# A change to a kernel

A Trainium2 kernel in raw Bass. Each change is traced through the code before it is run; then its result is given, and at the end why.

## The inputs

From the reference program:

~~~python
kernel_name = 'mk_conv_seq_d2_conv_nhwc512_r4_3c9ce2'
~~~

The reference program's inputs, by name, type and shape:

~~~text
x: float32 [4, 32, 32, 128]
L0_conv_attn_mask: float32 [16, 64, 64]
L0_conv_norm1_g: float32 [128]
L0_conv_norm1_b: float32 [128]
L0_conv_qkv_w: float32 [384, 128]
L0_conv_qkv_b: float32 [384]
L0_conv_proj_w: float32 [128, 128]
L0_conv_proj_b: float32 [128]
L0_conv_norm2_g: float32 [128]
L0_conv_norm2_b: float32 [128]
L0_conv_fc1_w: float32 [1024, 128]
L0_conv_fc1_b: float32 [1024]
L0_conv_fc2_w: float32 [128, 512]
L0_conv_fc2_b: float32 [128]
L1_conv_Wq: float32 [128, 16]
L1_conv_bq: float32 [16]
L1_conv_Wk: float32 [128, 16]
L1_conv_bk: float32 [16]
L1_conv_Wv: float32 [128, 128]
L1_conv_bv: float32 [128]
L1_conv_gamma: float32 [1]
~~~

## The kernel

This version passes the check below. Parts that the changes do not touch are left out, as marked.

~~~python
from contextlib import ExitStack
import concourse.bass as bass
import numpy as np
from concourse import mybir
F32 = mybir.dt.float32
F16 = mybir.dt.float16
BF16 = mybir.dt.bfloat16
ALU = mybir.AluOpType
ACT = mybir.ActivationFunctionType
AX = mybir.AxisListType
B, H, W, DIM = 4, 32, 32, 128
WIN, SHIFT = 8, 4
HEADS, HD = 16, 8
NWIN = (H // WIN) * (W // WIN)
WTOK = WIN * WIN
PAIRS = NWIN * B // 2
TOK = B * H * W
CHUNK = 512
CHUNKS = TOK // CHUNK
# ... lines 20 to 26 left out
WSCALE = 64.0
MSCALE = 256.0
RSCALE = 1024.0
ROWS = 32
HP = HEADS // 2
MAXROW = 3 * HD
def at(start, size):
    return bass.ds(start, size)
def build(nc, t):
    ctx = ExitStack()
    with ctx:
        def sb(name, shape, dt=F32):
            return ctx.enter_context(nc.sbuf_tensor(name, shape, dt))
        def sem(name):
            return ctx.enter_context(nc.semaphore(name))
# ... lines 42 to 50 left out
        rope = sb("rope", [128, 2, 2, HD])
# ... lines 52 to 71 left out
        x_all = sb("x_all", [128, PAIRS, DIM])
        a_all = sb("a_all", [128, PAIRS, 2, HP, HD])
        ah = sb("ah", [128, 2, TPC, 128], F16)
        al = sb("al", [128, 2, TPC, 128], F16)
        a_t = sb("a_t", [128, 2, TPC, 2, 128], F16)
        xb = sb("xb", [128, 2, TPC, DIM])
        x1 = sb("x1", [128, 2, TPC, DIM])
        stats2 = sb("stats2", [128, 2, TPC, 6])
        mv2 = sb("mv2", [128, 2, TPC, 2])
        veps2 = sb("veps2", [128, 2, TPC])
        rstd2 = sb("rstd2", [128, 2, TPC])
        nmean2 = sb("nmean2", [128, 2, TPC])
        nmr2 = sb("nmr2", [128, 2, TPC])
        yn = sb("yn", [128, 2, CHUNK])
        yh = sb("yh", [128, 2, CHUNK], F16)
        yl = sb("yl", [128, 2, CHUNK], F16)
        y_t = sb("y_t", [128, 2, 2, CHUNK], F16)
        wait_here = sb("wait_here", [128, 1])
        until_mlp = ExitStack()
# ... lines 91 to 98 stand in the diff
        ps = ctx.enter_context(nc.psum_tensor("ps", [128, 8, 512], F32))
        const_loaded = sem("const_loaded")
        qkv_loaded = sem("qkv_loaded")
        mask_loaded = sem("mask_loaded")
        attn_loaded = sem("attn_loaded")
        rest_loaded = sem("rest_loaded")
        x_loaded = [sem(f"x_loaded{c}") for c in range(CHUNKS)]
        rows_set = sem("rows_set")
        v_set = sem("v_set")
        gains_ready = sem("gains_ready")
        qkv_w_scaled = sem("qkv_w_scaled")
        qkv_w_hi = sem("qkv_w_hi")
        qkv_w_lo = sem("qkv_w_lo")
        qkv_b_sum = sem("qkv_b_sum")
        qkv_b_ready = sem("qkv_b_ready")
        proj_w_scaled = sem("proj_w_scaled")
        proj_w_hi = sem("proj_w_hi")
# ... lines 116 to 119 left out
        mask_lo = sem("mask_lo")
        mask_top = sem("mask_top")
        mask_known = sem("mask_known")
        fc1_b_sum = sem("fc1_b_sum")
        fc1_b_ready = sem("fc1_b_ready")
        fc1_w_scaled = sem("fc1_w_scaled")
        fc1_w_hi = sem("fc1_w_hi")
        fc1_w_lo = sem("fc1_w_lo")
        fc2_w_ready = sem("fc2_w_ready")
        ln_stats = sem("ln_stats")
        ln_pool = sem("ln_pool")
        ln_rstd = sem("ln_rstd")
        ln_norm = sem("ln_norm")
        ln_hi = sem("ln_hi")
        ln_lo = sem("ln_lo")
        ln_turned = sem("ln_turned")
        ln_ready = sem("ln_ready")
# ... lines 137 to 144 stand in the diff
        t1_done = sem("t1_done")
        qt_ready = sem("qt_ready")
        kd_ready = sem("kd_ready")
        ka_ready = sem("ka_ready")
        s_done = sem("s_done")
        max_done = sem("max_done")
        mhi_done = sem("mhi_done")
        mlo_done = sem("mlo_done")
        t2_done = sem("t2_done")
# ... lines 154 to 161 stand in the diff
        def wait(eng, s, value):
            if not isinstance(value, int) or value > 0:
                eng.wait_ge(s, value)
        block = ctx.enter_context(nc.Block())
        REST = ((fc1_w, "fc1_w"), (fc1_b, "fc1_b"), (fc2_w, "fc2_w"), (ident, "ident"), (proj_b, "proj_b"),
                (cols, "cols"), (fg_w, "fg_w"), (fg_b, "fg_b"), (wv, "wv"))
        REST_LOADS = 16 * len(REST)
        a_hi = sem("a_hi")
        a_lo = sem("a_lo")
        a_turned = sem("a_turned")
        at_ready = sem("at_ready")
        xb_ready = sem("xb_ready")
        prj_done = sem("prj_done")
        x1_ready = sem("x1_ready")
        l2_stats = sem("l2_stats")
        l2_pool = sem("l2_pool")
        l2_rstd = sem("l2_rstd")
# ... lines 179 to 193 left out
        def in_range(c, lag):
            return not isinstance(c, int) or 0 <= c - lag < CHUNKS
        def mlp_pool(pool):
            def rstd_of(c, u):
# ... lines 198 to 200 left out
                pool.tensor_tensor(nmean2[:, u, :], mv2[:, u, :, 0], ln_const[:, 2, :], ALU.mult).then_inc(l2_pool, 1)
# ... lines 202 to 204 left out
                pool.tensor_tensor(nmr2[:, u, :], nmean2[:, u, :], rstd2[:, u, :], ALU.mult).then_inc(l2_rstd, 1)
            def low_of_a(c, u):
                pool.wait_ge(a_hi, c + 1)
                wait(pool, a_turned, c - 1)
                pool.tensor_tensor(al[:, u].rearrange("p t d -> p (t d)"),
                                   a_all[:, at(c * TPC, TPC)].rearrange("p t e h d -> p (t e h d)"),
                                   ah[:, u].rearrange("p t d -> p (t d)"), ALU.subtract).then_inc(a_lo, 1)
            def low_of_y(c, u):
                pool.wait_ge(l2_hi, c + 1)
                wait(pool, l2_turned, c - 1)
                pool.tensor_tensor(yl[:, u, :], yn[:, u, :], yh[:, u, :], ALU.subtract).then_inc(l2_lo, 1)
            def residual(c, u):
                pool.wait_ge(rest_loaded, REST_LOADS)
                wait(pool, x1_ready, c - 1)
                pool.tensor_tensor(xb[:, u], x_all[:, at(c * TPC, TPC)],
                                   proj_b[:].unsqueeze(1).broadcast_to([128, TPC, DIM]), ALU.add).then_inc(xb_ready, 1)
# ... lines 221 to 229 left out
            def early(left):
# ... lines 231 to 234 left out
                if left == 1:
                    rstd_of(0, 0)
                    pool.wait_ge(fc1_w_hi, 1)
                    pool.tensor_tensor(fc1_w16[:, 1, :], w_scaled[:], fc1_w16[:, 0, :], ALU.subtract).then_inc(fc1_w_lo, 1)
# ... lines 239 to 242 left out
            def pads():
                pool.wait_ge(xb_ready, 3)
                for k, (rows, value) in enumerate(((f_rows[64:128], 0.0), (g_rows[64:128], 0.0), (mh[:], 0.0),
                                                   (g_rows[64:65], MSCALE), (g_rows[96:97], 1.0))):
                    wait(pool, pads_set, k)
                    pool.memset(rows, value).then_inc(pads_set, 1)
                pool.wait_ge(pads_set, 5)
            return body, early, pads
        def mlp_pe(pe):
            def fc1(b, v, k):
                if k == 0:
                    pe.wait_ge(l2_ready, b + 1)
                for block_, bank, done, used in ((HBLK + k, GATE_BANK[k % 2], gate_done, silu_done),
                                                 (k, UP_BANK[k % 2], up_done, h_done)):
                    wait(pe, used, b * HBLK + k - 1)
                    for n, (ws, ys) in enumerate(((0, 0), (1, 0), (0, 1))):
# ... lines 259 to 261 left out
            def fc2(b, k):
# ... lines 263 to 265 left out
                pe.matmul(ps[:, OUT_BANK, :], fc2_ws[:, k, :], hid[:, k % 2, :], start=(k == 0), stop=False,
                          skip_group_check=True).then_inc(h_used, 1)
            def project(c, u):
                pe.wait_ge(at_ready, c + 1)
                wait(pe, x1_ready, c)
                for k in range(TPC):
                    for n, (xs, ws) in enumerate(((0, 0), (0, 1), (1, 0))):
                        last = pe.matmul(ps[:, PRJ_BANK, 128 * k:128 * k + 128], a_t[:, u, k, xs, :],
                                         proj_w16[:, ws, :], start=(k == 0 and n == 0), stop=(n == 2),
                                         skip_group_check=True)
# ... lines 276 to 279 left out
            def turn_a(u):
                out = ps[:, AT_BANK, :].bitcast(F16).rearrange("p (t s q) -> p t s q", t=TPC, s=2)
                for s, src in enumerate((ah, al)):
                    for k in range(TPC):
                        for e in range(2):
                            for r in range(2):
                                rows = slice(64 * r, 64 * r + 64)
                                last = pe.transpose(out[rows, k, s, 64 * e:64 * e + 64],
                                                    src[rows, u, k, 64 * e:64 * e + 64], ident16[rows, rows])
                last.then_inc(a_turned, 1)
            def turn_y(c, u):
# ... lines 291 to 293 left out
                for s, src in enumerate((yh, yl)):
# ... lines 295 to 297 left out
            def body(c, u):
# ... lines 299 to 314 left out
                if in_range(c, 1):
                    fc2(c - 1, HBLK - 1)
                    for k in range(TPC):
                        last = pe.matmul(ps[:, OUT_BANK, 128 * k:128 * k + 128], x1[:, v, k, :], ident[:],
                                         start=False, stop=True, skip_group_check=True)
# ... lines 320 to 336 left out
        def mlp_dve(dve):
            def hidden(b, k):
# ... lines 339 to 341 left out
                dve.scalar_tensor_tensor(out=hid[:, k % 2, :], in0=ps[:, UP_BANK[k % 2], :],
                                         scalar=fc1_bias[:, k:k + 1], in1=sg[:, k % 2, :], op0=ALU.add,
                                         op1=ALU.mult).then_inc(h_done, 1)
            def residual_sum(c, u):
# ... lines 346 to 348 left out
                dve.scalar_tensor_tensor(out=x1[:, u].rearrange("p t q -> p (t q)"), in0=ps[:, PRJ_BANK, :],
                                         scalar=1.0 / WSCALE, in1=xb[:, u].rearrange("p t q -> p (t q)"),
                                         op0=ALU.mult, op1=ALU.add).then_inc(x1_ready, 1)
# ... lines 352 to 362 left out
            def normalise(c, u):
                dve.wait_ge(l2_rstd, c + 1)
                wait(dve, l2_lo, c - 1)
                for k in range(TPC):
                    last = dve.tensor_scalar(yn[:, u, 128 * k:128 * k + 128], x1[:, u, k, :],
                                             rstd2[:, u, k:k + 1], nmr2[:, u, k:k + 1], ALU.mult, ALU.add)
# ... lines 369 to 396 left out
            def early(left):
# ... lines 398 to 402 left out
                if left == 1:
# ... lines 404 to 408 left out
                    dve.tensor_scalar(fc1_bias[:, 0:HBLK], fc1_bias[:, 0:HBLK], WSCALE, None, ALU.mult)\
# ... lines 410 to 415 left out
        def mlp_act(act):
            def gate(b, k):
                act.wait_ge(gate_done, b * HBLK + k + 1)
                wait(act, h_done, b * HBLK + k - 1)
                act.activation(sg[:, k % 2, :], ps[:, GATE_BANK[k % 2], :], ACT.Silu,
                               bias=fc1_bias[:, HBLK + k:HBLK + k + 1], scale=1.0 / WSCALE).then_inc(silu_done, 1)
            def high_of_a(c, u):
                act.wait_ge(norm_done, min(c * TPC + TPC, PAIRS) if isinstance(c, int) else PAIRS)
# ... lines 424 to 449 left out
            def early(left):
# ... lines 451 to 459 left out
                if left == 1:
                    high_of_a(1, 1)
                    high_of_y(0, 0)
                    act.activation(fc2_ws[:].rearrange("p k d -> p (k d)"), fc2_w[:].rearrange("p k d -> p (k d)"),
                                   ACT.Copy, scale=1.0 / WSCALE).then_inc(fc2_w_ready, 1)
            return body, early
        with ExitStack() as st:
            def tmp(name, shape, dt=F32):
                return st.enter_context(nc.sbuf_tensor(name, shape, dt))
            stats = tmp("stats", [128, CHUNKS, TPC, 6])
            mv = tmp("mv", [128, CHUNKS, TPC, 2])
            veps = tmp("veps", [128, CHUNKS, TPC])
            rstd = tmp("rstd", [128, CHUNKS, TPC])
            nmean = tmp("nmean", [128, CHUNKS, TPC])
            nmr = tmp("nmr", [128, CHUNKS, TPC])
            warm = tmp("warm", [128, 1])
            xn = tmp("xn", [128, 2, CHUNK])
            xh = tmp("xh", [128, 2, CHUNK], F16)
            xl = tmp("xl", [128, 2, CHUNK], F16)
            mrest = tmp("mrest", [128, 2, NWIN, WTOK])
            ta = tmp("ta", [128, 2, 2, HEADS, HD])
            tb = tmp("tb", [128, 2, 2, HEADS, HD])
            rot = tmp("rot", [128, 2, 2, HEADS, HD])
            q_t = tmp("q_t", [128, 2, 4, 128], F16)
# ... lines 484 to 491 stand in the diff
            v_ps = ps[:, T2_BANK, 256:256 + DIM]
# ... lines 493 to 500 stand in the diff
            def peeled(body, norm, low, turn, numbers):
                for n in numbers:
# ... lines 503 to 510 stand in the diff
            def first_steps(eng, body, norm=nothing, low=nothing, turn=nothing):
                peeled(body, norm, low, turn, range(FIRST, 0))
            def other_steps(eng, body, mlp_early, norm=nothing, low=nothing, turn=nothing):
                peeled(body, norm, low, turn, range(0, LOOP_FROM))
                with eng.Fori(LOOP_FROM // 2, LOOP_TO // 2) as it:
                    for u in range(2):
                        body(it * 2 + u, it, u)
                for n in range(LOOP_TO, LAST + 1):
                    body(n, n // 2, n % 2)
                    mlp_early(LAST - n)
            def steps(eng, body, mlp_early, **parts):
                first_steps(eng, body, **parts)
                other_steps(eng, body, mlp_early, **parts)
            def valid(n, lag):
                return not isinstance(n, int) or 0 <= n - lag < PAIRS
            def turned_keys(copy, u, groups):
                for j in groups:
                    rows = slice(ROWS * j, ROWS * j + ROWS)
                    last = copy(k_t[rows, u, j], t1_ps[rows, 1])
# ... lines 530 to 532 left out
            def _(sp):
                for c in range(CHUNKS):
# ... lines 535 to 538 left out
            @block.tensor
            def _(pe):
                def ln_turn(c):
                    pe.wait_ge(ln_lo, c + 1)
                    wait(pe, ln_ready, c)
                    out = ps[:, PV_BANK, :].bitcast(F16).rearrange("p (t s q) -> p t s q", s=2, t=TPC)
                    for s, src in enumerate((xh, xl)):
                        for k in range(TPC):
                            last = pe.transpose(out[:, k, s, :], src[:, c % 2, 128 * k:128 * k + 128], ident16[:])
                    last.then_inc(ln_turned, 1)
                pe.wait_ge(const_loaded, 32)
                ln_turn(0)
                pe.wait_ge(qkv_loaded, 48)
                pe.matmul(ps[0:33, S_BANK, 0:3 * DIM], g1b1[:, 1:2].broadcast_to([128, 33]), qkv_w[:], start=True,
                          stop=True).then_inc(qkv_b_sum, 1)
                ln_turn(1)
                ln_turn(2)
# ... lines 556 to 562 stand in the diff
                        pe.matmul(out, xn_all[:, at(i, 1), xs, :].rearrange("p a q -> p (a q)"),
                                  qkv_w16[:, ws, cols], start=(n == 0), stop=False, skip_group_check=True)
                    return pe.matmul(out, sel33[:], qkv_b16[:, cols], start=False, stop=True,
                                     skip_group_check=True)
                def scores(bank, left, right, w, side, parts):
                    for part in range(parts):
                        for b in range(2):
                            mm = mask16[:, part, side, at(w, 1), :].broadcast_to([128, 8, WTOK])
                            pe.matmul(ps[:, bank + b, :].rearrange("p (h k) -> p h k", h=8), identb[:], mm,
                                      start=(part == 0), stop=False, skip_group_check=True)
                    for h in range(HEADS):
                        for e in range(2):
                            last = pe.matmul(
                                ps[64 * e:64 * e + 64, bank + h // 8, WTOK * (h % 8):WTOK * (h % 8) + WTOK],
                                left(h, e), right(h, e), start=False, stop=True, skip_group_check=True)
                    return last
                def turn(out, rows):
                    for c in range(4):
                        last = pe.transpose(out[:, c, :], rows[:, 4 * c:4 * c + 4, :].rearrange("p h r -> p (h r)"),
                                            ident16[:])
                    return last
                def body(n, it, u, parts):
# ... lines 585 to 588 left out
                        return lambda h, e: k_t[:, par, h % 4, h // 4, 64 * e:64 * e + 64]
                    if valid(n, -2):
                        wait(pe, rope_done, n + 2)
                        pe.wait_ge(ln_ready, (n + 2) // TPC + 1 if isinstance(n, int) and n < LOOP_FROM else CHUNKS)
                        project(qkv_ps[:, 0:2 * DIM], n + 2, slice(0, 2 * DIM)).then_inc(qk_done, 1)
                    if valid(n, 0):
                        wait(pe, kd_ready, n + 1)
                        wait(pe, ka_ready, n + 1)
                        wait(pe, max_done, n)
                        scores(S_BANK, queries(q_t, u), keys(u), it, 0, parts).then_inc(s_done, 1)
                    if valid(n, 1):
                        wait(pe, q2_ready, n)
                        wait(pe, exp_done, n - 1)
                        scores(ST_BANK, keys(v), queries(q_t2, v), it if u else it - 1, 1, parts).then_inc(st_done, 1)
                    if valid(n, -1):
                        wait(pe, lo_done, n + 2)
                        wait(pe, kd_ready, n + 1)
# ... lines 606 to 624 stand in the diff
                        wait(pe, mlo_done, n + 1)
                        wait(pe, q2_ready, n)
                        turn(t2_ps, q_rows[:, u]).then_inc(t2_done, 1)
                first_steps(pe, lambda n, it, u: body(n, it, u, 1), turn=ln_turn)
                pe.wait_ge(mask_hi, 1)
                pe.wait_ge(mask_known, 1)
                rest = pe.value_load(mask_any[0:1, 0:1].bitcast(mybir.dt.int32))
                with pe.If(rest > 0):
                    pe.wait_ge(mask_lo, 1)
                    other_steps(pe, lambda n, it, u: body(n, it, u, 3), mlp_pe(pe)[1], turn=ln_turn)
                with pe.If(rest < 1):
                    other_steps(pe, lambda n, it, u: body(n, it, u, 1), mlp_pe(pe)[1], turn=ln_turn)
            @block.vector
            def _(dve):
                for rows in (k_t, q_rows, k_rows):
                    dve.memset(rows[:].bitcast(F32), 0.0).then_inc(rows_set, 1)
                dve.wait_ge(rows_set, 3)
# ... lines 642 to 651 left out
                def ln_norm_of(c):
# ... lines 653 to 656 left out
                    for k in range(TPC):
                        last = dve.tensor_scalar(xn[:, c % 2, 128 * k:128 * k + 128], x_all[:, TPC * c + k, :],
                                                 rstd[:, c, k:k + 1], nmr[:, c, k:k + 1], ALU.mult, ALU.add)
# ... lines 660 to 663 left out
                dve.tensor_scalar(gains[:], g1b1[:], WSCALE, None, ALU.mult).then_inc(gains_ready, 1)
# ... lines 665 to 672 left out
                dve.tensor_scalar(qkv_b16[:], b_sum[:], WSCALE, None, ALU.mult).then_inc(qkv_b_ready, 1)
                dve.wait_ge(qkv_b_ready, 2)
                dve.scalar_tensor_tensor(out=qkv_b16[32:33, :], in0=b_sum[32:33, :], scalar=WSCALE,
                                         in1=qkv_b16[32:33, :], op0=ALU.mult, op1=ALU.subtract).then_inc(qkv_b_ready, 1)
                dve.wait_ge(mask_hi, 1)
                dve.tensor_tensor(mrest[:], mask_f[:], mask16[:, 0], ALU.subtract).then_inc(mask_rest, 1)
                ln_norm_of(3)
                ln_stats_of(EARLY + 1)
                def norm(c):
                    if c == EARLY + 1:
                        dve.wait_ge(mask_mid, 1)
                        dve.tensor_reduce(mask_max[:], mask16[:, 1, 0].rearrange("p w k -> p (w k)"), AX.X, ALU.max,
                                          apply_absolute_value=True).then_inc(mask_top, 1)
                    ln_norm_of(c)
                    if c + 1 < CHUNKS:
                        ln_stats_of(c + 1)
                dve.wait_ge(attn_loaded, 16 * len(ATTN))
                def body(n, it, u):
                    v = 1 - u
                    if valid(n, -2):
                        dve.wait_ge(qk_done, n + 3)
                        wait(dve, r_done, n + 1)
                        x = qkv_ps[:, 0:2 * DIM].rearrange("p (a h d) -> p a h d", a=2, h=HEADS)
                        for dst, k in ((ta, 0), (tb, 1)):
# ... lines 697 to 710 stand in the diff
                                          AX.X, ALU.max).then_inc(max_done, 1)
                        dve.wait_ge(max_done, n + 1)
                        hi = q_rows[:, u, :, MAXROW]
                        lo = q_rows[:, u, :, MAXROW + 1]
                        dve.tensor_scalar(hi, mx[:, u, :], -1.0 / MSCALE, None, ALU.mult).then_inc(mhi_done, 1)
                        dve.wait_ge(mhi_done, n + 1)
                        dve.scalar_tensor_tensor(out=lo, in0=mx[:, u, :], scalar=-1.0 / MSCALE, in1=hi,
                                                 op0=ALU.mult, op1=ALU.subtract).then_inc(mlo_done, 1)
                    if valid(n, -1):
# ... lines 720 to 739 stand in the diff
            def _(act):
                for dst, name in ((ln_const, "ln_const"), (ident16, "ident16")):
                    act.dma_start(dst[:], t[name]).then_inc(const_loaded, 16)
                for dst, name in ((g1b1, "g1b1"), (qkv_w, "qkv_w"), (qkv_b, "qkv_b")):
                    act.dma_start(dst[:], t[name]).then_inc(qkv_loaded, 16)
                act.dma_start(mask_f[:], t["mask"]).then_inc(mask_loaded, 16)
                for dst, name in ATTN:
                    act.dma_start(dst[:], t[name]).then_inc(attn_loaded, 16)
                def copy(out, in_):
                    return act.activation(out, in_, ACT.Copy)
                def ln_hi_of(c):
                    act.wait_ge(ln_norm, c + 1)
                    if c >= 2:
                        act.wait_ge(ln_turned, c - 1)
                        act.wait_ge(ln_lo, c - 1)
                    copy(xh[:, c % 2, :], xn[:, c % 2, :]).then_inc(ln_hi, 1)
                def ln_turned_of(c):
# ... lines 757 to 765 stand in the diff
                    .then_inc(qkv_w_scaled, 1)
                act.wait_ge(qkv_w_scaled, 1)
                copy(qkv_w16[:, 0, :], w_scaled[:, 0:3 * DIM]).then_inc(qkv_w_hi, 1)
                ln_hi_of(1)
                ln_turned_of(0)
                act.wait_ge(mask_loaded, 16)
                copy(mask16[:, 0], mask_f[:]).then_inc(mask_hi, 1)
                ln_turned_of(1)
                ln_hi_of(2)
                ln_turned_of(2)
                act.wait_ge(mask_rest, 1)
                copy(mask16[:, 1], mrest[:]).then_inc(mask_mid, 1)
                ln_hi_of(3)
                act.wait_ge(attn_loaded, 16 * len(ATTN))
                act.activation(proj_ws[:], proj_w[:], ACT.Copy, scale=WSCALE).then_inc(proj_w_scaled, 1)
                act.wait_ge(proj_w_scaled, 1)
                copy(proj_w16[:, 0, :], proj_ws[:]).then_inc(proj_w_hi, 1)
                def body(n, it, u):
# ... lines 784 to 790 stand in the diff
                        act.wait_ge(qt_ready, n + 2)
                        turned_keys(copy, v, (2, 3)).then_inc(ka_ready, 1)
                    if valid(n, 0):
                        act.wait_ge(t2_done, n + 1)
                        copy(q_t2[:, u], t2_ps).then_inc(q2_ready, 1)
                    if valid(n, 1):
                        act.wait_ge(v_done, n)
# ... lines 798 to 826 stand in the diff
                    pool.tensor_tensor(veps[:, c, :], mv[:, c, :, 1], ln_const[:, 1, :], ALU.add).then_inc(ln_pool, 1)
                    pool.tensor_tensor(nmean[:, c, :], mv[:, c, :, 0], ln_const[:, 2, :], ALU.mult).then_inc(ln_pool, 1)
                    pool.wait_ge(ln_pool, 3 * c + 2)
                    pool.tensor_tensor(rstd[:, c, :], veps[:, c, :], ln_const[:, 0, :], ALU.pow).then_inc(ln_pool, 1)
                    pool.wait_ge(ln_pool, 3 * c + 3)
                    pool.tensor_tensor(nmr[:, c, :], nmean[:, c, :], rstd[:, c, :], ALU.mult).then_inc(ln_rstd, 1)
                def ln_lo_of(c):
                    pool.wait_ge(ln_hi, c + 1)
                    if c >= 2:
                        pool.wait_ge(ln_turned, c - 1)
                    pool.tensor_tensor(xl[:, c % 2, :], xn[:, c % 2, :], xh[:, c % 2, :], ALU.subtract)\
                        .then_inc(ln_lo, 1)
                ln_rstd_of(0)
                ln_rstd_of(1)
                ln_lo_of(0)
                ln_rstd_of(2)
                ln_lo_of(1)
                pool.wait_ge(qkv_w_hi, 1)
                pool.tensor_tensor(qkv_w16[:, 1, :], w_scaled[:, 0:3 * DIM], qkv_w16[:, 0, :], ALU.subtract)\
# ... lines 846 to 849 left out
                def norm(c):
# ... lines 851 to 854 left out
                    if c + 1 < CHUNKS:
                        ln_rstd_of(c + 1)
                    if c + 1 == CHUNKS:
                        pool.wait_ge(proj_w_hi, 1)
                        pool.tensor_tensor(proj_w16[:, 1, :], proj_ws[:], proj_w16[:, 0, :], ALU.subtract)\
                            .then_inc(proj_w_lo, 1)
                    if c == EARLY + 2:
                        pool.wait_ge(mask_known, 1)
                        with pool.If(pool.value_load(mask_any[0:1, 0:1].bitcast(mybir.dt.int32)) > 0):
                            pool.tensor_tensor(mask16[:, 2].rearrange("p s w k -> p (s w k)"),
                                               mrest[:].rearrange("p s w k -> p (s w k)"),
                                               mask16[:, 1].rearrange("p s w k -> p (s w k)"), ALU.subtract)\
                                .then_inc(mask_lo, 1)
                pool.wait_ge(rows_set, 4)
                def body(n, it, u):
                    v = 1 - u
                    if valid(n, -1):
                        pool.wait_ge(hi_done, n + 2)
                        pool.tensor_tensor(q_rows[:, v, :, 16:24], rot[:, v, 0], q_rows[:, v, :, 0:8], ALU.subtract)
                        pool.memset(q_rows[:, v, :, MAXROW:MAXROW + 2], 0.0)
                        pool.tensor_tensor(k_rows[:, v, :, 8:16], rot[:, v, 1], k_rows[:, v, :, 0:8], ALU.subtract)\
                            .then_inc(lo_done, 1)
                    if valid(n, -2):
                        pool.wait_ge(rope_done, n + 3)
                        wait(pool, hi_done, n + 1)
                        pool.tensor_tensor(
                            rot[:, u].rearrange("p a h (s d) -> p (a h) s d", s=2),
# ... lines 882 to 890 stand in the diff
        sg = sb("sg", [128, 2, CHUNK])
        hid = sb("hid", [128, 2, CHUNK])
        f_rows = sb("f_rows", [128, 2, NB], F16)
        g_rows = sb("g_rows", [128, 2, NB], F16)
        mh = sb("mh", [128, BT, 64], F16)
        def mlp_steps(eng, body, pads=lambda: None):
            body(1, 1)
            pads()
            with eng.Fori(1, CHUNKS // 2 - 1) as it:
                for u in range(2):
                    body(it * 2 + u, u)
            for c in range(CHUNKS - 2, CHUNKS + 2):
                body(c, c % 2)
        @block.gpsimd
        def _(pool):
            body, early, pads = mlp_pool(pool)
# ... lines 907 to 951 left out
        with ExitStack() as st:
            def tmp(name, shape, dt=F32):
                return st.enter_context(nc.sbuf_tensor(name, shape, dt))
# ... lines 955 to 976 left out
            def two(bank, rows=slice(0, 128)):
                return ps[rows, bank:bank + 2, :].rearrange("p a b -> p (a b)")
            def low_weights(eng, key):
                wait(eng, pv4_done, key - H_BUFS + 1)
                eng.tensor_tensor(el[:, key % H_BUFS, :], e4[:, key % E_BUFS, :], eh[:, key % H_BUFS, :],
                                  ALU.subtract).then_inc(el_done, 1)
# ... lines 983 to 1000 left out
            def _(pe):
                def tokens(b, first, count):
                    return x2_all[:, b].rearrange("p w q -> p (w q)")[:, first:first + count]
                def out4(b, u, m):
# ... lines 1005 to 1007 left out
                    for n, (part, weights) in enumerate(((0, eh), (1, eh), (0, el))):
                        for k in range(2):
                            last = pe.matmul(ps[:, PV4 + k, :], val[:, u, part, m, :],
                                             weights[:, (b * BT + m) % H_BUFS, 512 * k:512 * k + 512],
                                             start=(m == 0 and n == 0), stop=(m == BT - 1 and n == 2),
                                             skip_group_check=True)
# ... lines 1014 to 1020 left out
                def project_v(b):
                    for n in range(BT):
                        last = pe.matmul(ps[:, AUX + n // 4, 128 * (n % 4):128 * (n % 4) + 128],
                                         tokens(b, 128 * n, 128), wv[:], start=(n % 4 == 0), stop=True,
                                         skip_group_check=True)
                    last.then_inc(v4_done, 1)
                pe.wait_ge(x2_done, CHUNKS // 2)
                pe.wait_ge(silu_done, CHUNKS * HBLK)
                pe.wait_ge(h_done, CHUNKS * HBLK)
                project_fg(0, S4, 0, (0,))
                project_fg(1, ST4, 0, (0,))
                pe.wait_ge(x2_done, CHUNKS)
                def body(b, half, u, cur, nxt):
# ... lines 1034 to 1037 left out
                    if cur:
                        pe.wait_ge(mh_ready, b * BT + BT)
                        pe.wait_ge(sum4_done, b * BT + last_use(b, S4))
                        for n in range(BT):
                            last = pe.matmul(ps[64:128, S4 + n // 4, 128 * (n % 4):128 * (n % 4) + 128], mh[:, n, :],
                                             ident16[:], start=(n % 4 == 0), stop=True, skip_group_check=True)
# ... lines 1044 to 1055 left out
                    for n in range(BT):
# ... lines 1057 to 1080 left out
                        if cur and n == 0:
                            pe.wait_ge(rec4_done, b * 3 + 3)
                            wait(pe, div_done, b * 2)
                            for m in range(BT):
                                for k in range(2):
                                    last = pe.matmul(ps[:, PV4 + m // 4, 128 * (m % 4):128 * (m % 4) + 128],
                                                     rh[:, u, k, m:m + 1].broadcast_to([128, 128]), ident16[:],
                                                     start=(m % 4 == 0 and k == 0), stop=(k == 1), skip_group_check=True)
# ... lines 1089 to 1096 left out
            def _(dve):
                dve.wait_ge(pads_set, 5)
                dve.tensor_tensor(gbv[:], cols[:, 1:2], cols[:, 2:3], ALU.mult).then_inc(pads_set, 1)
                dve.tensor_scalar(gamma_s[:], cols[:, 1:2], 1.0 / (RSCALE * VSCALE), None, ALU.mult).then_inc(pads_set, 1)
                dve.tensor_tensor(fg_bm[:], fg_b[:, 0:2], fg_b[:, 2:4], ALU.mult).then_inc(pads_set, 1)
                dve.wait_ge(pads_set, 8)
                def divided(b, half, u, nxt):
# ... lines 1104 to 1106 left out
                    for k in range(2):
                        dve.tensor_tensor(o4[:, k, :], ps[:, PV4 + k, :], r_rows[:, 512 * k:512 * k + 512], ALU.mult)\
# ... lines 1109 to 1111 left out
                def maximum_hi(tile, n):
                    dve.wait_ge(max4_done, tile + 1)
                    dve.tensor_scalar(mh[:, n, 0:1], mx[:, n:n + 1], 1.0 / MSCALE, None, ALU.mult).then_inc(mh_tmp, 1)
                def maximum_lo(tile, n):
                    dve.wait_ge(mh_tmp, tile + 1)
                    dve.scalar_tensor_tensor(out=mh[:, n, 32:33], in0=mh[:, n, 0:1], scalar=-MSCALE,
                                             in1=mx[:, n:n + 1], op0=ALU.mult, op1=ALU.add).then_inc(mh_ready, 1)
                def maximum_sum(tile, n):
                    dve.wait_ge(mh_ready, tile + 1)
                    dve.scalar_tensor_tensor(out=mq[:, n:n + 1], in0=mh[:, n, 0:1], scalar=MSCALE,
                                             in1=mh[:, n, 32:33], op0=ALU.mult, op1=ALU.add).then_inc(mq_ready, 1)
                def body(b, half, u, cur, nxt):
                    v = 1 - u
                    if cur:
                        dve.wait_ge(mt_done, b + 1)
                        dve.tensor_copy(f_rows[64:128, u, :], two(S4, slice(64, 128))).then_inc(mrow_ready, 1)
                    if nxt:
                        for k, (rows, bank) in enumerate(((f_rows, S4), (g_rows, g_bank(b)))):
                            dve.wait_ge(fg_hi, b * 2 + k + 3)
                            dve.scalar_tensor_tensor(out=rows[0:64, v, :], in0=two(bank, slice(0, 64)),
                                                     scalar=fg_b[:, k:k + 1], in1=fgh[:, k, :], op0=ALU.add,
                                                     op1=ALU.subtract).then_inc(fg_ready, 1)
                    if b >= 1:
                        divided(b - 1, 0, v, True)
                    if nxt:
                        dve.wait_ge(v4_ready, b + 2)
                        dve.scalar_tensor_tensor(out=val[:, v, 1].rearrange("p n d -> p (n d)"), in0=two(AUX),
                                                 scalar=VSCALE, in1=val[:, v, 0].rearrange("p n d -> p (n d)"),
                                                 op0=ALU.mult, op1=ALU.subtract).then_inc(v4_lo, 1)
# ... lines 1141 to 1166 left out
                    if nxt:
                        dve.wait_ge(sum4_done, b * BT + 2 * BT)
                        dve.reciprocal(rec4[:], den[:, v, :]).then_inc(rec4_done, 1)
                        dve.wait_ge(rec4_done, b * 3 + 4)
                        dve.tensor_scalar(rh[:, v, 0, :], rec4[:], RSCALE, None, ALU.mult).then_inc(rec4_done, 1)
                        dve.wait_ge(rec4_done, b * 3 + 5)
                        dve.scalar_tensor_tensor(out=rh[:, v, 1, :], in0=rec4[:], scalar=RSCALE, in1=rh[:, v, 0, :],
                                                 op0=ALU.mult, op1=ALU.subtract).then_inc(rec4_done, 1)
                steps(dve, body)
            @block.scalar
            def _(act):
                act.wait_ge(pads_set, 8)
                def body(b, half, u, cur, nxt):
                    v = 1 - u
                    if nxt:
                        for k, bank in enumerate((S4, g_bank(b))):
                            act.wait_ge(fg_done, b * 2 + k + 3)
                            wait(act, fg_ready, b * 2 + 2)
                            act.activation(fgh[:, k, :], two(bank, slice(0, 64)), ACT.Identity,
# ... lines 1186 to 1189 left out
                    for m in range(BT + 1):
                        if cur and m < BT:
                            act.wait_ge(st4_done, b * BT + m + 1)
                            wait(act, el_done, b * BT + m - E_BUFS + 1)
                            act.activation(e4[:, m % E_BUFS, :], two(st_bank(m, nxt)), ACT.Exp).then_inc(exp4_done, 1)
# ... lines 1195 to 1202 left out
                        if nxt and m >= 1:
                            act.wait_ge(mq_ready, b * BT + BT + m)
                            wait(act, sum4_done, b * BT + BT + m - 2)
                            act.activation(e_sum[:, m % 2, :], two(s_bank(m - 1, cur)), ACT.Exp, bias=mq[:, m - 1:m],
# ... lines 1207 to 1232 left out
def _rope_tables():
    d1 = HD // 4
# ... lines 1235 to 1237 left out
    rows = np.broadcast_to(ang[:, None, :], (WIN, WIN, d1)).reshape(WTOK, d1)
    cols = np.broadcast_to(ang[None, :, :], (WIN, WIN, d1)).reshape(WTOK, d1)
    a = np.concatenate([rows, cols], 1).astype(np.float32)
# ... lines 1241 to 1243 left out
    table = np.stack([c, s]) / WSCALE
    both = np.stack([table * HD ** -0.5, table], 2)
    both = np.concatenate([both, both], 1)
    return np.ascontiguousarray(both.transpose(1, 0, 2, 3)).astype(np.float32)
def kernel(**inputs):
# ... lines 1249 to 1258 left out
    x = x.reshape(B, nh, WIN, nw, WIN, DIM).transpose(1, 3, 0, 2, 4, 5).reshape(PAIRS, 2 * WTOK, DIM)
    ch = np.arange(DIM).reshape(HP, 2, HD).transpose(1, 0, 2).reshape(DIM)
# ... lines 1261 to 1270 left out
    data = {
        "x": x.transpose(1, 0, 2),
        "qkv_w": qkv_w.T,
        "qkv_b": np.broadcast_to(qkv_b, (33, 3 * DIM)),
# ... lines 1275 to 1282 left out
        "proj_b": np.broadcast_to(L0("proj_b"), (128, DIM)),
# ... lines 1284 to 1286 left out
        "cols": np.stack([L0("fc2_b"), np.broadcast_to(L1("gamma"), (DIM,)), L1("bv"), zero], 1),
# ... lines 1288 to 1290 left out
        "ln_const": np.broadcast_to(np.array([-0.5, EPS, -1], np.float32)[:, None], (128, 3, TPC)),
# ... lines 1292 to 1303 left out
~~~

## The check

Each version is built for the chip and then run in the instruction-level simulator with its race detector on. The run must end, and the outputs must be finite and agree with the reference within bounds. A version can fail by a data race, a semaphore race, a deadlock, NaN or inf, wrong values, a read of memory that it has not written, or a refusal by the build. The simulator fills memory that was never written with NaN and refuses most reads of bytes that still belong to an earlier tile.

## Change 1, to the kernel above

~~~diff
--- before.py
+++ after.py
@@ -91,8 +91,7 @@
         mask_f = until_mlp.enter_context(nc.sbuf_tensor("mask_f", [128, 2, NWIN, WTOK], F32))
         mask16 = until_mlp.enter_context(nc.sbuf_tensor("mask16", [128, 3, 2, NWIN, WTOK], BF16))
         xn_all = until_mlp.enter_context(nc.sbuf_tensor("xn_all", [128, PAIRS, 2, 128], F16))
-        v_hi = until_mlp.enter_context(nc.sbuf_tensor("v_hi", [128, 2, HP, 2, 2, HD + 1], F16))
-        v_lo = until_mlp.enter_context(nc.sbuf_tensor("v_lo", [128, 2, HP, 2, 2, HD + 1], F16))
+        v_sb = until_mlp.enter_context(nc.sbuf_tensor("v_sb", [128, 2, HP, 2, 2, HD + 1], F32))
         q_rows = until_mlp.enter_context(nc.sbuf_tensor("q_rows", [128, 2, HEADS, ROWS], F16))
         k_rows = until_mlp.enter_context(nc.sbuf_tensor("k_rows", [128, 2, HEADS, ROWS], F16))
         k_t = until_mlp.enter_context(nc.sbuf_tensor("k_t", [128, 2, 4, 4, 128], F16))
@@ -137,8 +136,7 @@
         qk_done = sem("qk_done")
         v_done = sem("v_done")
         rope_done = sem("rope_done")
-        vhi_done = sem("vhi_done")
-        vlo_done = sem("vlo_done")
+        v_ready = sem("v_ready")
         r_done = sem("r_done")
         hi_done = sem("hi_done")
         lo_done = sem("lo_done")
@@ -154,8 +152,6 @@
         q2_ready = sem("q2_ready")
         st_done = sem("st_done")
         exp_done = sem("exp_done")
-        phi_done = sem("phi_done")
-        plo_done = sem("plo_done")
         pv_done = sem("pv_done")
         rec_done = sem("rec_done")
         norm_done = sem("norm_done")
@@ -484,8 +480,6 @@
             q_t2 = tmp("q_t2", [128, 2, 4, 128], F16)
             mx = tmp("mx", [128, 2, HEADS])
             e_buf = tmp("e_buf", [128, 2, HEADS, WTOK])
-            p_hi = tmp("p_hi", [128, 2, HEADS, WTOK], F16)
-            p_lo = tmp("p_lo", [128, 2, HEADS, WTOK], F16)
             rec = tmp("rec", [128, 2, HP, 2])
             S_BANK, ST_BANK, QKV_BANK, T1_BANK, T2_BANK, PV_BANK = 0, 2, 4, 5, 6, 7
             qkv_ps = ps[:, QKV_BANK, :]
@@ -493,8 +487,8 @@
             t1_ps = ps[:, T1_BANK, :].bitcast(F16).rearrange("p (a c q) -> p a c q", a=2, c=4)
             t2_ps = ps[:, T2_BANK, 0:256].bitcast(F16).rearrange("p (c q) -> p c q", c=4)
             pv_ps = ps[:, PV_BANK, 0:HP * 4 * (HD + 1)].rearrange("p (h e r d) -> p h e r d", h=HP, e=2, r=2)
-            FIRST, LAST = -2, PAIRS + 2
-            LOOP_FROM, LOOP_TO = 4, PAIRS - 2
+            FIRST, LAST = -2, PAIRS + 1
+            LOOP_FROM, LOOP_TO = 4, PAIRS - 4
             EARLY = 3
             def nothing(c):
                 pass
@@ -503,8 +497,10 @@
                     c = n - FIRST + EARLY
                     if c < CHUNKS:
                         low(c)
+                    if c == CHUNKS - 1:
+                        turn(c)
                     body(n, n // 2, n % 2)
-                    if c < CHUNKS:
+                    if c < CHUNKS - 1:
                         turn(c)
                     if c + 1 < CHUNKS:
                         norm(c + 1)
@@ -556,7 +552,7 @@
                 pe.wait_ge(qkv_w_lo, 1)
                 pe.wait_ge(qkv_b_ready, 3)
                 pe.wait_ge(attn_loaded, 16 * len(ATTN))
-                pe.wait_ge(v_set, 4)
+                pe.wait_ge(v_set, 3)
                 pe.wait_ge(rows_set, 4)
                 def project(out, i, cols):
                     for n, (xs, ws) in enumerate(((0, 0), (0, 1), (1, 0))):
@@ -606,19 +602,19 @@
                         wait(pe, ka_ready, n + 1)
                         turn(t1_ps[:, 0], q_rows[:, v])
                         turn(t1_ps[:, 1], k_rows[:, v]).then_inc(t1_done, 1)
-                    if valid(n, 3):
-                        wait(pe, plo_done, n - 2)
-                        wait(pe, norm_done, n - 3)
+                    if valid(n, 2):
+                        wait(pe, exp_done, n - 1)
+                        wait(pe, v_ready, n - 1)
+                        wait(pe, norm_done, n - 2)
                         pe.wait_ge(ln_ready, CHUNKS)
                         for hp in range(HP):
-                            out = pv_ps[:, hp].rearrange("p e r d -> p (e r d)")
-                            for k, (p, w) in enumerate(((p_hi, v_hi), (p_hi, v_lo), (p_lo, v_hi))):
-                                last = pe.matmul(out, p[:, v, 2 * hp:2 * hp + 2, :].rearrange("p h q -> p (h q)"),
-                                                 w[:, v, hp].rearrange("p e r d -> p (e r d)"),
-                                                 start=(k == 0 and hp == 0), stop=(k == 2), skip_group_check=True)
+                            last = pe.matmul(pv_ps[:, hp].rearrange("p e r d -> p (e r d)"),
+                                             e_buf[:, u, 2 * hp:2 * hp + 2, :].rearrange("p h q -> p (h q)"),
+                                             v_sb[:, u, hp].rearrange("p e r d -> p (e r d)"),
+                                             start=(hp == 0), stop=True, skip_group_check=True)
                         last.then_inc(pv_done, 1)
                     if valid(n, 1):
-                        wait(pe, vlo_done, n - 1)
+                        wait(pe, v_ready, n - 1)
                         wait(pe, q2_ready, n)
                         project(v_ps, n - 1, slice(2 * DIM, 3 * DIM)).then_inc(v_done, 1)
                     if valid(n, 0):
@@ -697,14 +693,6 @@
                             last = dve.tensor_tensor(dst[:, u], x,
                                                      rope[:, k].unsqueeze(2).broadcast_to([128, 2, HEADS, HD]), ALU.mult)
                         last.then_inc(rope_done, 1)
-                    if valid(n, 2):
-                        dve.wait_ge(vhi_done, n - 1)
-                        for e in range(2):
-                            rows = slice(64 * e, 64 * e + 64)
-                            last = dve.tensor_tensor(
-                                v_lo[rows, u, :, e, :, 0:HD], v_ps[rows, :].rearrange("p (h r d) -> p h r d", r=2, d=HD),
-                                v_hi[rows, u, :, e, :, 0:HD], ALU.subtract)
-                        last.then_inc(vlo_done, 1)
                     if valid(n, 0):
                         dve.wait_ge(s_done, n + 1)
                         dve.tensor_reduce(mx[:, u, :], ps[:, S_BANK:S_BANK + 2, :].rearrange("p b (h k) -> p (b h) k", h=8),
@@ -720,20 +708,20 @@
                         dve.wait_ge(t1_done, n + 2)
                         dve.tensor_copy(q_t[:, v], t1_ps[:, 0]).then_inc(qt_ready, 1)
                         turned_keys(dve.tensor_copy, v, (0, 1)).then_inc(kd_ready, 1)
-                    if valid(n, 3):
-                        i = n - 3
-                        dve.wait_ge(pv_done, n - 2)
+                    if valid(n, 2):
+                        i = n - 2
+                        dve.wait_ge(pv_done, n - 1)
                         for r in range(2):
                             rows = slice(64 * r, 64 * r + 64)
-                            last = dve.reciprocal(rec[rows, v], pv_ps[rows, :, :, r, HD])
+                            last = dve.reciprocal(rec[rows, u], pv_ps[rows, :, :, r, HD])
                         last.then_inc(rec_done, 1)
-                        dve.wait_ge(rec_done, n - 2)
+                        dve.wait_ge(rec_done, n - 1)
                         for r in range(2):
                             rows = slice(64 * r, 64 * r + 64)
                             last = dve.tensor_tensor(
                                 a_all[rows, at(i, 1)].rearrange("p a e h d -> p h (a e) d"),
                                 pv_ps[rows, :, :, r, 0:HD],
-                                rec[rows, v].unsqueeze(3).broadcast_to([64, HP, 2, HD]), ALU.mult)
+                                rec[rows, u].unsqueeze(3).broadcast_to([64, HP, 2, HD]), ALU.mult)
                         last.then_inc(norm_done, 1)
                 steps(dve, body, mlp_dve(dve)[1], norm=norm)
             @block.scalar
@@ -757,9 +745,9 @@
                     act.wait_ge(ln_turned, c + 1)
                     copy(xn_all[:, TPC * c:TPC * c + TPC].rearrange("p t s q -> p (t s q)"),
                          ps[:, PV_BANK, :].bitcast(F16)).then_inc(ln_ready, 1)
-                act.wait_ge(v_set, 4)
+                act.wait_ge(v_set, 3)
                 act.wait_ge(rows_set, 4)
-                act.activation(warm[:], v_hi[:, 0, 0, 0, 0, 0:1], ACT.Exp)
+                act.activation(warm[:], v_sb[:, 0, 0, 0, 0, 0:1], ACT.Exp)
                 ln_hi_of(0)
                 act.wait_ge(gains_ready, 1)
                 act.activation(w_scaled[:, 0:3 * DIM], qkv_w[:], ACT.Identity, bias=0.0, scale=gains[:, 0:1])\
@@ -784,7 +772,7 @@
                     v = 1 - u
                     if valid(n, 1):
                         act.wait_ge(st_done, n)
-                        wait(act, plo_done, n - 2)
+                        wait(act, pv_done, n - 2)
                         act.activation(e_buf[:, v], ps[:, ST_BANK:ST_BANK + 2, :].rearrange("p b (h q) -> p (b h) q", h=8),
                                        ACT.Exp).then_inc(exp_done, 1)
                     if valid(n, -1):
@@ -798,29 +786,25 @@
                         wait(act, pv_done, n - 2)
                         for e in range(2):
                             rows = slice(64 * e, 64 * e + 64)
-                            last = copy(v_hi[rows, v, :, e, :, 0:HD],
+                            last = copy(v_sb[rows, v, :, e, :, 0:HD],
                                         v_ps[rows, :].rearrange("p (h r d) -> p h r d", r=2, d=HD))
-                        last.then_inc(vhi_done, 1)
+                        last.then_inc(v_ready, 1)
                     if valid(n, -2):
                         act.wait_ge(r_done, n + 3)
                         copy(q_rows[:, u, :, 0:16].rearrange("p h (r d) -> p h r d", r=2),
                              rot[:, u, 0].unsqueeze(2).broadcast_to([128, HEADS, 2, HD]))
                         copy(k_rows[:, u].rearrange("p h (r d) -> p h r d", d=HD)[:, :, 0:3:2, :],
                              rot[:, u, 1].unsqueeze(2).broadcast_to([128, HEADS, 2, HD])).then_inc(hi_done, 1)
-                    if valid(n, 1):
-                        act.wait_ge(exp_done, n)
-                        wait(act, pv_done, n - 2)
-                        copy(p_hi[:, v], e_buf[:, v]).then_inc(phi_done, 1)
                 steps(act, body, mlp_act(act)[1], norm=ln_hi_of, turn=ln_turned_of)
             @block.gpsimd
             def _(pool):
-                for k, (part, value) in enumerate(((v_hi[:], 0.0), (v_lo[:], 0.0),
-                                                   (v_hi[0:64, :, :, 0, :, HD:HD + 1], WSCALE),
-                                                   (v_hi[64:128, :, :, 1, :, HD:HD + 1], WSCALE))):
+                for k, (part, value) in enumerate(((v_sb[:], 0.0),
+                                                   (v_sb[0:64, :, :, 0, :, HD:HD + 1], WSCALE),
+                                                   (v_sb[64:128, :, :, 1, :, HD:HD + 1], WSCALE))):
                     if k >= 1:
                         pool.wait_ge(v_set, k)
                     pool.memset(part, value).then_inc(v_set, 1)
-                pool.wait_ge(v_set, 4)
+                pool.wait_ge(v_set, 3)
                 pool.wait_ge(const_loaded, 32)
                 def ln_rstd_of(c):
                     pool.wait_ge(ln_stats, 2 * c + 2)
@@ -882,9 +866,6 @@
                             ta[:, u].rearrange("p a h (s d) -> p (a h) s d", s=2),
                             tb[:, u].rearrange("p a h (s d) -> p (a h) s d", s=2)[:, :, ::-1, :], ALU.add)\
                             .then_inc(r_done, 1)
-                    if valid(n, 2):
-                        pool.wait_ge(phi_done, n - 1)
-                        pool.tensor_tensor(p_lo[:, u], e_buf[:, u], p_hi[:, u], ALU.subtract).then_inc(plo_done, 1)
                 steps(pool, body, mlp_pool(pool)[1], norm=norm, low=ln_lo_of)
         until_mlp.close()
         x2_all = sb("x2_all", [128, B, NWIN, WTOK])
~~~

### Trace

1. The hunks, in order.
- SBUF: `v_hi`, `v_lo` (F16) become one F32 `v_sb`, shape [128, 2, HP, 2, 2, HD+1].
- Semaphores: `vhi_done`, `vlo_done` become `v_ready`; `phi_done`, `plo_done` go.
- `p_hi`, `p_lo` go.
- `LAST` goes from 34 to 33, `LOOP_TO` from 30 to 28 (PAIRS = 32, CHUNKS = 8, TPC = 4).
- `peeled`: `turn(7)` moves ahead of `body`.
- PE waits `v_set` 3.
- PE: PV moves to lag 2, one fp32 matmul per `hp` from `e_buf[:, u]` and `v_sb[:, u]` into bank 7; the V projection waits `v_ready`.
- DVE: the `v_lo` block goes; the normalisation moves to lag 2 with `rec[:, u]`.
- ACT: `v_set` 3, `warm` reads `v_sb`; Exp waits `pv_done`; the V copy writes `v_sb` and increments `v_ready`; the `p_hi` copy goes.
- Pool: three memsets of `v_sb`; the `p_lo` block goes.

2. Space and legality. `v_sb` is 2·8·2·2·9·4 = 2304 bytes per partition, equal to the two F16 tensors, and `p_hi`, `p_lo` are freed. The new matmul has stationary [128, 128] fp32, moving [128, 36] fp32, output 36 columns at 36·hp, 288 columns in bank 7. Both operands are fp32 in SBUF and the output is fp32 in PSUM. `start=(hp == 0)` clears the bits of the bank on all four quadrants; hp 1..7 write disjoint columns with clear bits and overwrite, the idiom of the Trainium skill, "PSUM — Partial Sum Buffer".

3. First writes of `v_sb`. The memset covers the whole tensor (`v_set` 1), the two WSCALE columns follow (2, 3), each behind `wait_ge(v_set, k)`. PE and ACT wait for 3, which is reached. `warm` reads zeros.

4. Loop bounds. `Fori(2, 14)` runs n = 4..27, with pairs n−2 ≥ 2 and n+2 ≤ 29 in range. The tail runs n = 28..33 with `mlp_early(5..0)`; before it ran n = 30..34 with `mlp_early(4..0)`. A call with left = 5 is new. Only the `left == 1` arms are printed, and they compare by equality; the other arms are left out. With left = 1 at n = 32, `high_of_a(1, 1)` waits `norm_done >= 8`, long met.

5. Counts per step. Pair p: Exp at ACT step p+1 into slot v = p%2, giving `exp_done` = p+1; V copy at step p+1 into slot p%2, giving `v_ready` = p+1; PV at PE step n = p+2 reads slot u = p%2. It waits `exp_done >= n−1 = p+1` and `v_ready >= p+1`: n=2 waits 1 and 1 for pair 0, n=33 waits 32 and 32 for pair 31. The slots and counts agree. DVE at step n waits `pv_done >= n−1` = p+1, `rec_done >= n−1`, and writes `a_all` at i = n−2, which is 31 at n = 33.

6. Overwrites of slots. Exp at step n writes slot (n−1)%2, last read by PV of pair n−3; `wait(act, pv_done, n - 2)` is that PV's count. The V copy has the same line. PE produces that count at its step n−1, needing only ACT's step n−2, so no cycle. `v_ps` for pair n−1 overwrites pair n−2, whose copy is count n−1: `wait(pe, v_ready, n - 1)`. Bank 7 for pair n−2 overwrites pair n−3, normalised at count n−2: `wait(pe, norm_done, n - 2)`. `rec[:, u]` is rewritten after `pv_done >= n−1`, which stands behind `norm_done >= n−2`, past its reader at count n−3.

7. Waits lost with removed blocks. DVE loses `vhi_done`; it no longer reads `v_ps`. Does bank 6 see a new engine pair? PE's V write at step n waits `q2_ready >= n` (the ACT read of `t2_ps`, step n−1) and `v_ready >= n−1`. ACT's V copy at step n follows `act.wait_ge(t2_done, n + 1)` for n ≤ 31, and PE's next `t2_ps` turn at step n+1 follows its wait on `v_ready >= n` for n+1 ≤ 32. Bank 6 stays ordered. ACT loses `wait_ge(exp_done, n)`, which served only the `p_hi` read. Pool loses `phi_done`, which served only `p_lo`.

8. Bank 7 between layer-norm turns and PV. In `peeled`, c = n+5, so c = 7 at n = 2. PV at n = 2 has `pe.wait_ge(ln_ready, CHUNKS)`, and the hunk puts `turn(7)` ahead of `body(2)` on PE and ACT. Can it be met? PE `ln_turn(7)` waits `ln_lo >= 8` and `ln_ready >= 7`. Pool's `low(7)` comes before its `body(2)` and waits `ln_hi >= 8`, which ACT issues in `norm(7)` after `body(1)` and `turn(6)`. PE's `ln_turn(6)` follows PE `body(1)` and needs `ln_lo >= 7`, issued before Pool's `body(1)`. ACT `ln_hi_of(7)` needs `ln_norm >= 8` from DVE after its `body(1)`.

9. Do the bodies up to n = 1 need anything from step 2? ACT `body(1)` waits `st_done >= 1`, `t2_done >= 2`, `v_done >= 1` (all PE `body(1)`) and `r_done >= 4` (Pool `body(1)`, needing `rope_done >= 4` from DVE `body(1)`). PE `body(1)` waits `rope_done >= 3`, `ln_ready >= 1`, `lo_done >= 3` (Pool `body(1)`), `mlo_done >= 2` (DVE `body(1)`). DVE `body(1)` waits `t1_done >= 3` from PE `body(1)`. Nothing reaches into step 2. Pool's `norm(7)` (printed arm `c + 1 == CHUNKS`) waits `proj_w_hi`, issued before ACT's steps; lines 851 to 854 are left out. ACT then runs `ln_turned_of(7)`, waiting `ln_turned >= 8`, and gives `ln_ready` = 8 before its `body(2)`. The cycle is absent, and the first PV write to bank 7 follows the last ACT read of it.

10. Cycle check in a middle step, n = 10, on PE: PV waits `exp_done >= 9`, `v_ready >= 9` (ACT step 9) and `norm_done >= 8` (DVE step 9, needing `pv_done >= 8` from PE step 9). ACT step 9's V copy needs `v_done >= 9` from PE step 9. All waits point backward. DVE step 10 waits `pv_done >= 9` at the end of its body, while PE's later wait `mlo_done >= 11` is met earlier in that DVE body, so both proceed.

11. The tail against the MLP early work. The early arms now sit one step earlier in absolute n (left = k at n = 33−k), and so do PV and normalisation. The score, T1, T2 and V stages did not move: the last use of S banks and bank 5 lies at n = 31 and 30, of ST banks and bank 6 at n = 32. Left = 4, 3, 2, 1 fall after steps 29, 30, 31, 32 rather than 30..33. So the left = 4, 3 and 2 arms now each meet at least one more attention stage still live. A clash would need an early arm to read or write an attention bank; the values of `AT_BANK`, `PRJ_BANK` and the early arms of PE are left out, and no printed line shows one.

12. Values. exp(s − max) ≤ about 1 in fp32 times V·WSCALE in fp32, with the WSCALE column as denominator, is the same quotient as before without the dropped lo·lo term. The Trainium skill does not say that an fp32 matmul loses precision; the result is expected to be at least as close.

13. Weighing. No printed line gives a fault. The riskiest new access is PV's write to bank 7 at n = 2, closed by `pe.wait_ge(ln_ready, CHUNKS)` with `turn(7)` moved ahead of `body`. The remaining risk is the shifted tail of step 11, a possible bank race resting on lines left out. The version is expected to pass.

Verdict before the run: it passes the check (chance of passing: 62 in 100).

### Result

The version passed the check. It also gave the right result on a Trainium2 chip.

## Why change 1 passed

A near version deadlocked:

~~~text
DeadlockException: Deadlock detected!
simulate(): machine quiescent with 50 timeline(s) still parked — deadlock:
  core 0 I-1631: parked on SemWait { wait: SyncWait { sync_type: semaphore, id: 143, ant_name: Some("ln_ready"), wait_mode: sem_ge_imm, wait_value: Some(8), wait_reg: None }, receive_overhead_ns: 29 }
  core 0 I-2667: parked on SemWait { wait: SyncWait { sync_type: semaphore, id: 163, ant_name: Some("pv_done"), wait_mode: sem_ge_imm, wait_value: Some(1), wait_reg: None }, receive_overhead_ns: 7 }
[cut]
~~~

From that version to this one:

~~~diff
--- before.py
+++ after.py
@@ -489,5 +489,5 @@
             pv_ps = ps[:, PV_BANK, 0:HP * 4 * (HD + 1)].rearrange("p (h e r d) -> p h e r d", h=HP, e=2, r=2)
             FIRST, LAST = -2, PAIRS + 1
-            LOOP_FROM, LOOP_TO = 4, PAIRS - 2
+            LOOP_FROM, LOOP_TO = 4, PAIRS - 4
             EARLY = 3
             def nothing(c):
@@ -498,6 +498,8 @@
                     if c < CHUNKS:
                         low(c)
+                    if c == CHUNKS - 1:
+                        turn(c)
                     body(n, n // 2, n % 2)
-                    if c < CHUNKS:
+                    if c < CHUNKS - 1:
                         turn(c)
                     if c + 1 < CHUNKS:
~~~

The tightest place is the first PV step. The rule comes from the code: a wait cannot be met when its producer stands later in the waiting engine's own stream. PV holds `pe.wait_ge(ln_ready, CHUNKS)`, value 8, which keeps its writes to `PV_BANK` behind ACT's last read of the layer-norm transposes there. The eighth increment comes from ACT's `ln_turned_of(7)`, which waits on PE's own `ln_turn(7)`.

In `peeled`, c = n + 5, so c = 7 at n = 2. In the original kernel PV had `valid(n, 3)` and first ran at n = 3, after `turn(7)` had followed `body(2)`; that lag protected the wait. With `valid(n, 2)` the wait falls inside `body(2)`.

The near version kept `turn(c)` after `body`. PE then waits for 8 while `ln_ready` can reach at most 7. I-1631 is parked on `ln_ready` 8. In the printed code only PE waits on `ln_ready`, and PV's wait at n = 2 is its first wait on that value. I-2667, parked on `pv_done` 1, is likely DVE's `dve.wait_ge(pv_done, n - 1)` at n = 2.

The lines `if c == CHUNKS - 1: turn(c)` ahead of `body` issue `ln_turn(7)` and `ln_turned_of(7)` first. Their inputs come from work through step 1 and from `low(7)`, which also precedes `body(2)`, so the count reaches 8. The other difference, `LOOP_TO`, changes only the steps from n = 28 on and does not bear on this deadlock.

The trace in hindsight. Step 8 decided it, with step 9: it placed c = 7 at n = 2 and showed that `ln_ready` reaches 8 before the first PV. Step 6 is false in "needing only ACT's step n−2": that PV also waits `norm_done >= n−3`, from DVE's step n−2; this points backward too, so the conclusion stands. Steps 4 and 11 rested on left-out `early` arms and bank constants, step 9 on Pool's left-out `norm` lines, step 12 on the skill's silence about fp32 precision. The pass settles the left = 5 call and the tail bank clash for the simulator; the chip run shows right values for these inputs.

To carry over. When a pipeline stage moves to a smaller lag, run its first step by hand and check each fixed-count wait in it: the work that produces the count must be issued ahead of that wait on the waiting engine, and on every other engine involved ahead of any wait that only work behind that wait can meet.
